# A change to a kernel

A Trainium2 kernel in raw Bass. Each change is traced through the code before it is run; then its result is given, and at the end why.

## The inputs

From the reference program:

~~~python
kernel_name = 'mk_xattn_ffn_d2_seqx_r8_7acc7f'
~~~

The reference program's inputs, by name, type and shape:

~~~text
x: float32 [8, 256, 128]
ctx_1024: float32 [8, 256, 128]
mask_Bx16xS2_ik1: int32 [8, 16, 256]
L0_xattn_Wq: float32 [128, 128]
L0_xattn_bq: float32 [128]
L0_xattn_Wk: float32 [128, 128]
L0_xattn_bk: float32 [128]
L0_xattn_Wv: float32 [128, 128]
L0_xattn_bv: float32 [128]
L0_ffn_W_router: float32 [128, 8]
L0_ffn_b_router: float32 [8]
L0_ffn_W1: float32 [8, 128, 512]
L0_ffn_b1: float32 [8, 512]
L0_ffn_W2: float32 [8, 512, 128]
L0_ffn_b2: float32 [8, 128]
L1_xattn_w_q: float32 [1024, 128]
L1_xattn_w_k: float32 [1024, 128]
L1_xattn_w_v: float32 [1024, 128]
L1_xattn_w_o: float32 [128, 1024]
L1_ffn_W_gate: float32 [128, 8]
L1_ffn_Wg: float32 [8, 128, 352]
L1_ffn_Wu: float32 [8, 128, 352]
L1_ffn_Wd: float32 [8, 352, 128]
~~~

## The kernel

This version passes the check below. Parts that the changes do not touch are left out, as marked.

~~~python
from contextlib import ExitStack
import numpy as np
import concourse.bass as bass
import concourse.mybir as mybir
from concourse.alu_op_type import AluOpType as ALU
F32, F32R, BF16 = mybir.dt.float32, mybir.dt.float32r, mybir.dt.bfloat16
I32, U32 = mybir.dt.int32, mybir.dt.uint32
ACT = mybir.ActivationFunctionType
AX = mybir.AxisListType.X
P = 128
B, S, D, H = 8, 256, 128, 16
QT = S // P
T = B * S
TT = T // P
# ... lines 15 to 18 left out
M1 = H // 2
E, TOPK = 8, 2
F0, F1 = 512, 352
C0 = F0 // P
C1 = -(-F1 // P)
FP1 = C1 * P
# ... lines 25 to 31 stand in the diff
NOWHERE = 5000
EPS = 1e-5
MASKED0 = float(2 ** 30)
MASKED1 = 1e30
BANK0 = (5, 4, 4, 5)
# ... lines 37 to 42 stand in the diff
W1_AT = (7, 8, 17)
# ... lines 44 to 50 stand in the diff
_b = {}
_n = 0
for _name, _w in (("tri", P), ("ones", P), ("ident", P), ("causal", 2 * P), ("selk", G * P), ("selq", G * P),
# ... lines 54 to 57 left out
def constants():
# ... lines 59 to 67 left out
    f[:, slice(*_c["region"])] = np.arange(E) * REGION
    f[:, slice(*_c["lots"])] = np.arange(T // P) * P
    order = np.concatenate([np.arange(NA), np.arange(NB_), np.arange(NS)])
    f[:, slice(*_c["order"])] = order
# ... lines 72 to 77 stand in the diff
    b[:, slice(*_b["ones"])] = 1
    b[:, slice(*_b["ident"])] = np.eye(P)
    b[:, slice(*_b["causal"])] = np.tile(np.where(p[None, :] > p[:, None], -MASKED1, 0), (1, 2))
# ... lines 81 to 87 left out
def program(nc, a, out):
    xs = [nc.dram_tensor(f"dispatch{n}", (ROWS, PAY), F32, kind="Internal").ap() for n in range(2)]
    yc = [nc.dram_tensor(f"results{n}", (TOPK * T, D), F32, kind="Internal").ap() for n in range(2)]
    with ExitStack() as ctx:
        def sb(name, shape, dt=F32):
            return ctx.enter_context(nc.sbuf_tensor(name, shape, dt))
        ps = ctx.enter_context(nc.psum_tensor("ps", [P, 8, 512], F32))
# ... lines 95 to 100 left out
        wo1 = sb("wo1", [P, M1, D])
# ... lines 102 to 132 left out
        cnt = sb("cnt", [1, E])
        ntl = sb("ntl", [1, E])
        dbl = sb("dbl", [1, E])
        sgl = sb("sgl", [1, E])
        ends = sb("ends", [1, 3, E + 1])
        taken = sb("taken", [1, 2, E + 1])
# ... lines 139 to 146 stand in the diff
        rec0 = sb("rec0", [P, QT, H])
        att0 = sb("att0", [P, QT, H, DK0])
        chib = sb("chib", [P, 2, S], F32R)
# ... lines 150 to 156 left out
        def cst(name):
            return cf[:, slice(*_c[name])]
# ... lines 159 to 162 left out
        dest = cst("dest").rearrange("p (t c) -> p t c", c=TOPK)
# ... lines 164 to 170 left out
        mx0 = work[:, 14336:14848].rearrange("p (g t n) -> p g t n", g=2, t=QT)
        scratch = ybuf[0:1, :, :, :, :].rearrange("p r c t d -> p (r c t d)")
# ... lines 173 to 179 stand in the diff
        v0 = work[:, 0:2048].rearrange("p (r t h n) -> p r t h n", r=2, t=QT, h=H)
        pt0 = work[:, 2048:12288].rearrange("p (h n) -> p h n", h=PT)
# ... lines 182 to 188 left out
        ot1 = work[:, 15360:17408].rearrange("p (m n) -> p m n", m=M1)
# ... lines 190 to 201 left out
        once = """consts_in bias_in xa_in xb_in wv_in wr_in wo_in b1_in b2_in mask_in
            wqk_in wqk_hi wqk_split w2_in wd_in
            cb_ready mask_clear mask_ones mask_ready half_set v0_clear v0_ready bias_chain bias_ready blank_set slots_blank0 slots_blank1
            idle_set qk_chi v_evac a_psum a_max mt_psum qm_ready b_psum b_exp ot_psum o_rec o_mul mx_clear seen_set
            s_psum s_max s_nb s_exp s_rec s_norm pt_psum pt_evac v1_evac op_psum wl_hi wl_split fin_in0 fin_in1 fin_in2 fin_in3 fin_one fin_sum fin_diag fin_psum fin_half out_done
            ctx_in0 ctx_in1 ctx_in2 w1p_in0 w1p_in1 passed_sp passed_ve passed_po ln0_stats rs0_ready ve_chain rs0_var""".split()
        twice = dict(ctx_hi=B, ctx_split=B, ln_stats0=0, ln_stats1=4 * B, rs_chain0=0, rs_chain1=B, rs_ready0=0, rs_ready1=B, xn_ready=B, xt_psum=B, x_hi=B, x_split=B,
# ... lines 209 to 215 stand in the diff
            twice.update({f"xe_in{k}": 16 * len(range(k, NU, 4)), f"we_in{k}": 16 * len(range(k, NU, 4)), f"es_out{k}": 16 * sum(1 + (u < ND) for u in range(k, NU, 4))})
        s = {n: ctx.enter_context(nc.semaphore(n)) for n in [*once, *twice]}
        def after(l, name, count):
            return s[name], count + l * twice[name]
# ... lines 220 to 222 left out
        def no(b):
            return 2 * b[0] + b[1]
# ... lines 225 to 274 left out
        def lanes(u):
            return 2 if u < ND else 1
# ... lines 277 to 292 stand in the diff
        def final_banks(q):
            return ps[:, 1 + 2 * q:3 + 2 * q, 0:D] if q < 3 else ps[:, 0:8:7, 0:D]
        @block.sync
        def _(sp):
# ... lines 297 to 299 left out
            sp.dma_start(ct[:, 0, :], a["ctxT"][:, 0:S]).then_inc(s["ctx_in0"], 16)
            sp.dma_start(cbi[:, :], a["cb"]).then_inc(s["cb_ready"], 16)
            sp.dma_start(wv0[:, :], a["wv0"]).then_inc(s["wv_in"], 16)
            sp.dma_start(ct[:, 1, :], a["ctxT"][:, S:2 * S]).then_inc(s["ctx_in1"], 16)
            sp.dma_start(x_sb[:, 4:TT, :], a["x"][4 * P:T, :].rearrange("(t p) d -> p t d", p=P)).then_inc(s["xb_in"], 16)
# ... lines 305 to 308 left out
            sp.dma_start(wo1[:, :, :], a["wo1"]).then_inc(s["wo_in"], 16)
            sp.dma_start(ct[:, 2, :], a["ctxT"][:, 2 * S:3 * S]).then_inc(s["ctx_in2"], 16)
# ... lines 311 to 332 left out
            sp.wait_ge(s["wqk_split"], 1)
            for w in range(2):
# ... lines 335 to 346 stand in the diff
                    sp.wait_ge(*after(l, "e_h", ups(l, t - 3)))
                m = 2 * F1 if l else F0
                src = a["wgu" if l else "w1"][:, bass.ds(expert(words[-1], t) * m, m)]
                sp.dma_start(w_up[:, k, 0:m], src).then_inc(s[f"we_in{k}"], 16)
            def tiles(l):
                words = []
                sp.wait_ge(s["table_ready"], tables(l, 0))
                for k in range(2):
                    sp.wait_ge(*after(l, f"sent{k}", 16 * QT * TOPK * (B - 2) // 2))
                if l == 0:
                    for k in range(2):
                        sp.wait_ge(s[f"slots_blank{k}"], 16 * (E + 1))
# ... lines 359 to 367 stand in the diff
                    tile(l, t, words)
            def results(l, c):
                for ch in range(TOPK):
                    src = yc[l][ch * T:(ch + 1) * T, :].rearrange("(p t) d -> p t d", p=P)[:, QT * no(c):QT * (no(c) + 1), :]
                    sp.dma_start(ybuf[:, par(c), ch, :, :], src).then_inc(s[f"y_in{par(c)}"], 16)
            def all_out(l):
                for k in range(4):
                    sp.wait_ge(*after(l, f"es_out{k}", outs(NU - 4 + k)))
# ... lines 376 to 383 left out
            sp.dma_start(w_dn[:, 0:E * C1 * D], a["wd"]).then_inc(s["wd_in"], 16)
# ... lines 385 to 393 left out
            for q in range(4):
# ... lines 395 to 397 left out
                sp.dma_start(dst, x_sb[:, q * TT // 4:(q + 1) * TT // 4, :]).then_inc(s["out_done"], 16)
            sp.wait_ge(s["out_done"], 64)
        @block.tensor
        def _(pe):
# ... lines 402 to 412 left out
            def project0(c, u):
# ... lines 414 to 428 left out
                for gi in range(2):
# ... lines 430 to 433 left out
                    mm = pe.matmul(o, sel[:, g * P:(g + 1) * P], maskb[:, no(c), :], start=False, stop=True)
                mm.then_inc(s["qk_psum"], 1)
            def values0(c, free):
                pe.wait_ge(*free)
                for t in range(QT):
                    o = ps[:, 5, t * P:(t + 1) * P]
                    pe.matmul(o, ct[:, ring(0, c), t * P:(t + 1) * P], wv0[:, :], start=True, stop=False)
                    mm = pe.matmul(o, cstb("ones"), cstb("bv"), start=False, stop=True)
                mm.then_inc(s["v_psum"], 1)
            def scores0(b, r):
# ... lines 444 to 452 left out
                for t in range(QT):
                    if ahead(b, 0):
                        for e in range(2):
                            g, j = divmod(2 * r + e, HB)
                            rows = slice(32 * j, 32 * j + 32)
# ... lines 458 to 495 left out
            def transpose_t2(l, b, free):
                if free:
                    pe.wait_ge(*free)
                pe.wait_ge(*after(l, "pay_ready", no(b) + 1))
                for t in range(QT):
                    tr = pe.transpose(m[:, t * P:(t + 1) * P], pay[:, par(b), t, 0, 0:D], ident)
                tr.then_inc(s["t2_psum"], 1)
            def logits(l, b, free):
                if free:
                    pe.wait_ge(*free)
                pe.wait_ge(*after(l, "t2_evac", no(b) + 1))
                for t in range(QT):
                    o = lg_at(l, b)[:, t * E:(t + 1) * E]
                    mm = pe.matmul(o, xnt[:, t * P:(t + 1) * P], wr[:, l, :], start=True, stop=bool(l), skip_group_check=True)
                    if l == 0:
                        mm = pe.matmul(o, cstb("ones"), cstb("br"), start=False, stop=True, skip_group_check=True)
                mm.then_inc(s["lg_psum"], 1)
            def prefix(l, b, free):
                if free:
                    pe.wait_ge(*free)
                pe.wait_ge(*after(l, "hots_done", no(b) + 1))
                if l == 0 and no(b) == 0:
                    pe.wait_ge(s["seen_set"], 1)
                pe.wait_ge(*after(l, "seen_done", 2 * no(b)))
                tri, ones = cstb("tri"), cstb("ones")
                at = pfx_at(l, b)
                pe.matmul(at[:, 0:QT * E], ones, seen[:, par(b), None, :].broadcast_to([P, QT, E]), start=True, stop=False,
                          skip_group_check=True)
                pe.matmul(at[:, 0:QT * E], tri, hots[:, :, :], start=False, stop=True, skip_group_check=True)
                mm = pe.matmul(at[:, E:QT * E], ones, hots[:, 0, :], start=False, stop=True, skip_group_check=True)
                if no(b) >= B - 3:
                    o = at[:, QT * E:(QT + 1) * E]
                    pe.matmul(o, ones, seen[:, par(b), :], start=False, stop=False, skip_group_check=True)
                    for t in range(QT):
                        mm = pe.matmul(o, ones, hots[:, t, :], start=False, stop=(t == QT - 1), skip_group_check=True)
                mm.then_inc(s["pfx_psum"], 1)
            def body0(b):
# ... lines 533 to 565 left out
                if has2:
                    if behind:
                        free = (s["o_mul"], no(d) + 1)
                    else:
                        free = (s["qm_ready"], 2 * no(b) + 2) if here else None
# ... lines 571 to 592 left out
            def last0(b):
# ... lines 594 to 601 left out
                pe.wait_ge(*after(0, "hp_done", no(d2) + 1))
# ... lines 603 to 615 left out
                transpose_t2(0, d, None)
                scores0(b, 7)
# ... lines 618 to 639 stand in the diff
                tile_down(0, 2)
                tile_in(0, 4)
                tile_up(0, 4)
# ... lines 643 to 645 left out
            def tile_in(l, t):
                if first_in_word(t):
                    pe.wait_ge(s["table_ready"], tables(l, t))
                    words.append(word_of(pe, l, t))
                chosen.append(expert(words[-1], t))
                pe.wait_ge(*after(l, f"xe_in{t % 4}", 16 * (t // 4 + 1)))
                if t:
                    pe.wait_ge(*after(l, "e_xt", t))
                if t and split(t - 1):
                    pe.wait_ge(*after(l, "e_xl", t - NA - 1))
                for k in range(lanes(t)):
                    tr = pe.transpose(ps[:, 0, k * P:(k + 1) * P], xt[:, t % 4, k, 0:D], ident)
                tr.then_inc(s["e_x"], 1)
            def up(l, u, half_, c, bank, c0):
                n, ff = lanes(u) * P, F1 if l else F0
                f = min(P, ff - c * P)
                cols = slice(half_ * ff + c * P, half_ * ff + c * P + f)
                if split(u):
                    for k, (i, j) in enumerate(((0, 0), (0, 1), (1, 0))):
                        mm = pe.matmul(ps[0:f, bank, c0:c0 + n], wsp[l][:, u % 2, i, cols], exs[:, u % 2, j, :], start=(k == 0), stop=(k == 2))
# ... lines 666 to 668 left out
            def tile_up(l, u, parts=(0, 1)):
# ... lines 670 to 675 left out
                if l == 0:
# ... lines 677 to 679 left out
                    for c in range(2 * parts[0], 2 * parts[-1] + 2):
                        mm = up(l, u, 0, c, h_banks(u)[c // 2], (c % 2) * S)
# ... lines 682 to 690 left out
            def tile_down(l, u, parts=(0, 1)):
                cc, ff = (C1, F1) if l else (C0, F0)
                if u == 0:
                    pe.wait_ge(s["wd_in" if l else "w2_in"], 16)
                pe.wait_ge(*after(l, "e_htev", ups(l, u + 1)))
                if l == 0:
                    pe.wait_ge(*after(l, "e_hta", u + 1))
                if u:
                    pe.wait_ge(*after(l, "e_yev", u))
                e = chosen[NU * l + u]
                for k in parts[:lanes(u)]:
                    for c in range(cc):
                        f = min(P, ff - c * P)
                        mm = pe.matmul(y_at(l, u)[:, k * P:(k + 1) * P], ht[0:f, u % 2, c, k * P:(k + 1) * P],
                                       w_dn[0:f, bass.ds(e * (cc * D) + c * D, D)], start=(c == 0), stop=(c == cc - 1))
                if parts[:lanes(u)][-1] == lanes(u) - 1:
                    mm.then_inc(s["e_y"], 1)
# ... lines 708 to 719 left out
            words = []
# ... lines 721 to 738 left out
            def project1(c, u, bank=7):
# ... lines 740 to 744 left out
                for k in range(2):
                    for n, (i, j) in enumerate(((0, 0), (1, 0), (0, 1))):
                        mm = pe.matmul(ps[:, bank, k * S:(k + 1) * S], w1p[:, w, i, (mm_ + k) * P:(mm_ + k + 1) * P],
# ... lines 748 to 753 left out
            def values1(c, n, free, bank=7):
# ... lines 755 to 757 left out
                for k, (i, j) in enumerate(((0, 0), (1, 0), (0, 1))):
                    mm = pe.matmul(ps[:, bank, :], hl[:, par(c), 1, i, t * P:(t + 1) * P], w1p[:, 2, j, hf * 512:(hf + 1) * 512],
                                   start=(k == 0), stop=(k == 2))
                mm.then_inc(s["v_psum"], 1)
            def masks1(b, pp, first):
                if not (first and pp < 2):
                    pe.wait_ge(s["s_exp"], 8 * no(b) + pp - 1)
                for e in range(2):
                    bank = ps[:, 2 * (pp % 2) + e, :]
                    pe.matmul(bank[:, 0:3 * P].rearrange("p (c n) -> p c n", c=3)[:, 0:3:2, :], cstb("ident"),
                              cstb("causal").rearrange("p (c n) -> p c n", c=2), start=True, stop=True,
                              skip_group_check=True)
# ... lines 770 to 793 left out
            def mix1(b, pp, first):
# ... lines 795 to 798 left out
                if pp % 2 == 0 and not (first and pp == 0):
                    pe.wait_ge(*after(1, "pv_evac", 4 * no(b) + pp // 2))
                c0 = (pp % 2) * S
                for e in range(2):
                    pe.matmul(ps[64 * e:64 * e + 64, 6, c0:c0 + S], v1[:, par(b), 0, (2 * pp + e) * DK1:(2 * pp + e + 1) * DK1],
                              pt1[:, pp % 2, e, 0:S], start=True, stop=False, skip_group_check=True)
                for e in range(2):
                    mm = pe.matmul(ps[64 * e:64 * e + 64, 6, c0 + P:c0 + S],
# ... lines 807 to 821 stand in the diff
            pe.wait_ge(*after(0, "e_yev", NU))
            def qk(c, u):
# ... lines 824 to 957 left out
            def epilogue1(b):
                d, full = off(b, -1), (0, 1, 2)
# ... lines 960 to 963 left out
                turn1(b, 6, False)
                prefix(1, d, None)
# ... lines 966 to 989 stand in the diff
                    tile_up(1, t, full)
                    tile_down(1, t - 1)
                tile_down(1, NA - 1)
            pipeline(prologue1, body1, epilogue1)
            pe.wait_ge(*after(1, "hp_done", B))
            later_tiles(1)
            pe.wait_ge(*after(1, "x_add", 2 * B))
            pe.wait_ge(*after(1, "e_yev", NU))
# ... lines 998 to 1000 left out
            for q in range(4):
                pe.wait_ge(s["fin_diag"], q + 1)
                pe.wait_ge(s[f"fin_in{q}"], 16 * TOPK)
                for i in range(2):
                    for ch in range(TOPK):
                        mm = pe.matmul(final_banks(q)[:, i, :], diag[:, 2 * q + i, ch, :], yfin[:, ch, 4 * q + 2 + i, :],
                                       start=False, stop=(ch == TOPK - 1))
                mm.then_inc(s["fin_psum"], 1)
        @block.scalar
        def _(act):
# ... lines 1011 to 1013 left out
            def x_high(l, c, bank=7):
                act.wait_ge(*after(l, "xt_psum", no(c) + 1))
                act.activation(hl[:, par(c), 0, 0, :], ps[:, bank, 0:S], ACT.Copy).then_inc(s["x_hi"], 1)
            def low_base(c, u):
# ... lines 1018 to 1020 left out
                act.activation(base0[u % 2], ps[:, BANK0[u], :], ACT.Identity,
                               scale=cst("ck" if w else "cq")).then_inc(s["qk_chi"], 1)
# ... lines 1023 to 1039 left out
            def t2_out(l, b):
                act.wait_ge(*after(l, "t2_psum", no(b) + 1))
                act.activation(xnt[:, :], m[:, 0:S], ACT.Copy).then_inc(s["t2_evac"], 1)
# ... lines 1043 to 1072 left out
            def last0(b):
                d = off(b, -1)
                for r in range(R0):
# ... lines 1076 to 1081 left out
                        take_out0(b, 0)
                    if r == 6:
# ... lines 1084 to 1092 stand in the diff
                copy_x(0, 4)
                relus(4)
                weight_exp(0)
            words, chosen = [], []
            def copy_x(l, t):
                n = lanes(t) * P
                act.wait_ge(*after(l, "e_x", t + 1))
                if t >= 2:
                    act.wait_ge(*after(l, "e_h", ups(l, t - 1)))
                dst = exs[:, t % 2, 0, :] if split(t) else ex[:, t % 2, 0:n]
                act.activation(dst, ps[:, 0, 0:n], ACT.Copy).then_inc(s["e_xt"], 1)
                if split(t):
                    m = 2 * F1 if l else F0
                    act.wait_ge(*after(l, f"we_in{t % 4}", 16 * (t // 4 + 1)))
                    act.activation(wsp[l][:, t % 2, 0, 0:m], w_up[:, t % 4, 0:m], ACT.Copy).then_inc(s["e_wh"], 1)
            def relu(u):
                n = lanes(u) * P
                if first_in_word(u):
                    act.wait_ge(s["table_ready"], tables(0, u))
# ... lines 1112 to 1120 left out
            def relus(u):
                act.wait_ge(s["table_ready"], tables(0, u))
# ... lines 1123 to 1133 left out
            def silu(u, c):
                n, r, f = lanes(u) * P, u % 2, wide_of(c)
                act.wait_ge(*after(1, "e_h", C1 * u + c + 1))
                if u >= 2:
                    act.wait_ge(*after(1, "e_htev", C1 * (u - 2) + c + 1))
                act.activation(sg[0:f, r, c, 0:n], ps[0:f, gate_bank(u, c), 0:n], ACT.Silu).then_inc(s["e_hs"], 1)
# ... lines 1140 to 1233 left out
            def last1(b):
# ... lines 1235 to 1246 left out
                t2_out(1, d)
                take_out1(b, 1)
# ... lines 1249 to 1262 stand in the diff
                        silu(t, c)
            pipeline(prologue1, body1, epilogue1)
            copy_x(1, NA)
# ... lines 1266 to 1271 left out
            for k in range(4):
                act.wait_ge(*after(1, f"es_out{k}", outs(NU - 4 + k)))
# ... lines 1274 to 1280 left out
        def _(ve):
# ... lines 1282 to 1313 left out
            def norm_out(l, b):
                if no(b) >= 2:
                    ve.wait_ge(*after(l, f"sent{par(b)}", 16 * QT * TOPK * half(b)))
                normalise(l, b, 1, lambda t: pay[:, par(b), t, 0, 0:D], "pay_ready", after(l, "rs_ready1", no(b) + 1))
# ... lines 1318 to 1354 left out
            def choose(l, b, parts=range(4)):
# ... lines 1356 to 1370 left out
                if 3 in parts:
                    ve.wait_ge(*after(l, "hot_done", n + 1))
                    need(ve, *after(l, "seen_done", 2 * n))
                    ve.tensor_tensor(hots[:, :, :], hot[:, :, 0, :], hot[:, :, 1, :], ALU.add).then_inc(s["hots_done"], 1)
            def weight_gap(l):
                ve.wait_ge(*after(l, "top_done", 2 * B))
                ve.tensor_tensor(dlt[:, :], top[:, :, 1], top[:, :, 0], ALU.subtract).then_inc(s["diff_done"], 1)
            def weigh(l):
                w = wts[:, l, :, :]
                ve.wait_ge(*after(l, "exp_done", 1))
                ve.tensor_scalar(den[:, :], edl[:, :], 1.0, None, ALU.add).then_inc(s["wts_den"], 1)
# ... lines 1382 to 1384 left out
                ve.tensor_tensor(w[:, :, 1], edl[:, :], w[:, :, 0], ALU.mult).then_inc(s["wts_done"], 1)
                ve.wait_ge(*after(l, "wts_done", 1))
            def place(l, b, parts=(0, 1)):
                n = no(b)
                if 0 in parts:
                    ve.wait_ge(*after(l, "pfx_psum", n + 1))
                    if n in (B - 3, B - 1):
                        step(l, ve.tensor_tensor(cnt[:, :], totals(l, b), cst("region")[one, :], ALU.subtract))
                    pos = pfx_at(l, b)[:, 0:QT * E].rearrange("p (t e) -> p t e", t=QT)
                    ve.tensor_tensor(hp[:, :, :, :], hot[:, :, :, :], pos[:, :, None, :].broadcast_to([P, QT, TOPK, E]),
                                     ALU.mult).then_inc(s["hp_done"], 1)
                if 1 in parts:
                    ve.wait_ge(*after(l, "hp_done", n + 1))
                    with nc.allow_low_precision(reason="slots are whole numbers"):
                        ve.tensor_reduce(sloti[:, par(b), :, :], hp[:, :, :, :], AX, ALU.add).then_inc(s["slot_ready"], 1)
            def totals(l, b):
                return pfx_at(l, b)[0:1, QT * E:(QT + 1) * E]
            one = slice(0, 1)
            steps = [0, 0]
            def step(l, op):
                steps[l] += 1
                op.then_inc(s["table"], 1)
# ... lines 1407 to 1422 stand in the diff
                    step(l, ve.tensor_tensor(wholes[:, :, :], cnt[:, :, None].broadcast_to([1, E, 8]),
                                             cst("wholes")[one, None, :].broadcast_to([1, E, 8]), ALU.is_ge))
                    step(l, ve.tensor_reduce(dbl[:, :], wholes[:, :, :], AX, ALU.add))
                    step(l, ve.tensor_tensor_scan(ends[:, 2, 1:E + 1], cst("one8")[one, :], dbl[:, :], 0.0, ALU.mult, ALU.add))
                if 1 in parts:
                    step(l, ve.tensor_scalar(ends[:, 2, 1:E + 1], ends[:, 2, 1:E + 1], float(NA), None, ALU.min))
# ... lines 1429 to 1484 stand in the diff
                link(ve.scalar_tensor_tensor(out=x, in0=h, scalar=cst("part1")[split3, :], in1=x, op0=ALU.mult, op1=ALU.add))
                link(ve.tensor_copy(h, x))
                ve.scalar_tensor_tensor(out=o, in0=h, scalar=cst("part2")[split3, :], in1=x, op0=ALU.mult,
                                        op1=ALU.add).then_inc(s["bias_ready"], 1)
# ... lines 1489 to 1521 left out
            def last0(b):
# ... lines 1523 to 1530 left out
                added0(d)
                stats(0, d, 1)
# ... lines 1533 to 1552 stand in the diff
                take_y(0, 4)
            def copy_x0(t):
                ve.wait_ge(s["e_x"], t + 1)
                ve.tensor_copy(ex[:, t, :], ps[:, 0, 0:S]).then_inc(s["e_xt"], 1)
            words, chosen = [], []
# ... lines 1558 to 1567 left out
            def pick(u):
                if first_in_word(u):
                    words.append(word_of(ve, 0, u))
                chosen.append(expert(words[-1], u))
            def gate(u, c):
                n, r, f = lanes(u) * P, u % 2, wide_of(c)
                ve.wait_ge(*after(1, "e_hs", C1 * u + c + 1))
                if u >= 2:
                    ve.wait_ge(*after(1, "e_y", u - 1))
                ve.tensor_tensor(ht[0:f, r, c, 0:n], sg[0:f, r, c, 0:n], ps[0:f, gate_bank(u, c), S:S + n],
                                 ALU.mult).then_inc(s["e_htev"], 1)
            def gates(u):
                for c in range(C1):
                    gate(u, c)
            def split_low(l, u):
# ... lines 1583 to 1586 left out
                ve.tensor_tensor(exs[:, u % 2, 1, :], ps[:, 0, 0:S], exs[:, u % 2, 0, :], ALU.subtract).then_inc(s["e_xl"], 1)
                ve.wait_ge(*after(l, "e_wh", u - NA))
                ve.tensor_tensor(wsp[l][:, u % 2, 1, 0:m], w_up[:, u % 4, 0:m], wsp[l][:, u % 2, 0, 0:m], ALU.subtract).then_inc(s["e_wl"], 1)
# ... lines 1590 to 1596 stand in the diff
                    ve.wait_ge(*after(l, f"es_out{u % 4}", outs(u - 4)))
                if l == 0:
                    b2 = b2_bc[:, None, bass.ds(chosen[u] * D, D)].broadcast_to([P, n, D])
                    ve.tensor_tensor(ye[:, u % 4, 0:n, :], y, b2, ALU.add).then_inc(s["e_yev"], 1)
                else:
                    ve.tensor_copy(ye[:, u % 4, 0:n, :], y).then_inc(s["e_yev"], 1)
            ve.memset(idle[:, :], 0.0).then_inc(s["idle_set"], 1)
            ve.memset(whichp[:, :], 0.0).then_inc(s["mx_clear"], 1)
            ve.memset(ends[:, :, :], 0.0).then_inc(s["mx_clear"], 1)
            ve.memset(taken[:, :, :], 0.0).then_inc(s["mx_clear"], 1)
# ... lines 1607 to 1610 left out
            for part in range(2):
                for k in range(4):
                    stats0(k, part)
                ve.wait_ge(s["ln0_stats"], 4 * (part + 1))
# ... lines 1615 to 1619 left out
            ve.tensor_tensor(wqk[:, :, 1, :], stage[:, 0, :].rearrange("p (w n) -> p w n", w=2), wqk[:, :, 0, :],
                             ALU.subtract).then_inc(s["wqk_split"], 1)
# ... lines 1622 to 1748 left out
            def last1(b):
# ... lines 1750 to 1779 left out
                recip1(b, 6, False)
                norm_out(1, d)
# ... lines 1782 to 1811 stand in the diff
            enter1((0, 1))
            norm_in(1, (0, 1), False)
# ... lines 1814 to 1829 left out
            for q in range(4):
                ve.wait_ge(s[f"fin_in{q}"], 16 * TOPK)
# ... lines 1832 to 1840 left out
        def _(po):
# ... lines 1842 to 1850 left out
            def inverse_root(l, c, z):
                at = slice(QT * no(c), QT * no(c) + QT)
# ... lines 1853 to 1896 left out
            po.tensor_scalar(seen[:, 0, :], cst("region"), 1.0 / P, None, ALU.mult).then_inc(s["seen_set"], 1)
            context_split(0, (0, 1))
            norm_in0((0, 1))
            rows = blank[:, :].rearrange("p (n d) -> p n d", d=PAY)
# ... lines 1901 to 2012 left out
            po.tensor_scalar(seen[:, 0, :], cst("region"), 1.0 / P, None, ALU.mult).then_inc(s["seen_set"], 1)
# ... lines 2014 to 2078 left out
~~~

## The check

Each version is built for the chip and then run in the instruction-level simulator with its race detector on. The run must end, and the outputs must be finite and agree with the reference within bounds. A version can fail by a data race, a semaphore race, a deadlock, NaN or inf, wrong values, a read of memory that it has not written, or a refusal by the build. The simulator fills memory that was never written with NaN and refuses most reads of bytes that still belong to an earlier tile.

## Change 1, to the kernel above

~~~diff
--- before.py
+++ after.py
@@ -25,7 +25,7 @@
 NA, NB_, NS = 5, 10, 9
 ND = NA + NB_
 NU = ND + NS
-WORDS = 2 + 5
+WORDS = 2 + 3 + 3
 REGION = T + P
 ROWS = E * REGION + 2 * P
 PAY = D + 1
@@ -37,6 +37,7 @@
 HBANK = ((1, 4), (2, 3))
 SC0 = float(DK0) ** -0.5
 PT = 5 * HB
+TABLE = 2 + 12 + 3 + 12 + 15
 R0 = H // 2
 LEAD = 6
 SC1 = float(DK1) ** -0.5
@@ -44,7 +45,7 @@
 _c = {}
 _n = 0
 for _name, _w in (("ident", P), ("cq", 1), ("ck", 1), ("part1", 1), ("part2", 1), ("one8", E),
-                  ("choice", E), ("region", E), ("lots", T // P), ("order", NU), ("step", NU), ("wholes", T // (2 * P)), ("dest", TT * TOPK)):
+                  ("choice", E), ("region", E), ("lots", T // P), ("order", NU), ("step", NU), ("wholes", T // (2 * P)), ("dest", TT * TOPK), ("eights", 4)):
     _c[_name] = (_n, _n + _w)
     _n += _w
 CF = _n
@@ -72,6 +73,7 @@
     f[:, slice(*_c["wholes"])] = (np.arange(T // (2 * P)) + 1) * 2 * P
     f[:, slice(*_c["step"])] = order * np.where(np.arange(NU) < ND, 2 * P, P)
     dest = TT * p[:, None, None] + np.arange(TT)[None, :, None] + T * np.arange(TOPK)[None, None, :]
+    f[:, slice(*_c["eights"])] = 8.0 ** np.arange(4)
     f[:, slice(*_c["dest"])] = dest.reshape(P, -1)
     b = np.zeros((P, CB), np.float32)
     b[:, slice(*_b["tri"])] = p[:, None] < p[None, :]
@@ -139,8 +141,8 @@
         gone = sb("gone", [1, E])
         skip = sb("skip", [1, 2, E])
         whichp = sb("whichp", [1, 4 * WORDS])
-        which = [whichp[:, 0:NA], whichp[:, 8:8 + NU - NA]]
-        packf = sb("packf", [1, WORDS])
+        which = [whichp[:, 0:NA], whichp[:, 8:8 + NB_], whichp[:, 20:20 + NS]]
+        packm = sb("packm", [1, 4 * WORDS])
         before = sb("before", [1, NU])
         tile_e = sb("tile_e", [1, 2, WORDS], I32)
         tile_row = sb("tile_row", [1, 2, NU], I32)
@@ -173,7 +175,7 @@
         lots = scratch[:, 0:E * T // P].rearrange("p (e n) -> p e n", e=E)
         wholes = scratch[:, 128:128 + E * 8].rearrange("p (e n) -> p e n", e=E)
         past = scratch[:, 256:256 + NU * E].rearrange("p (n e) -> p n e", e=E)
-        pastn = scratch[:, 640:640 + NU * E].rearrange("p (n e) -> p n e", e=E)
+        pastn = scratch[:, 640:640 + NU * (E + 1)].rearrange("p (n e) -> p n e", e=E + 1)
         wqk = ra[:, 0:2048].rearrange("p (w l n) -> p w l n", w=2, l=2)
         qb = ra[:, 2048:4096].rearrange("p (r g n) -> p r g n", r=2, g=G)
         kb = ra[:, 4096:6144].rearrange("p (r g n) -> p r g n", r=2, g=G)
@@ -209,7 +211,7 @@
                      qk_psum=4 * B, qk_ready=4 * B, v_psum=B, pv_psum=4 * B, pv_evac=2 * B, x_add=B,
                      pay_ready=B, pay_dest=2 * B, pay_copy=B, t2_psum=B, t2_evac=B, lg_psum=B, top_done=2 * B, idx_done=2 * B,
                      hot_done=B, hots_done=B, seen_done=2 * (B - 1), diff_done=1, exp_done=1, wts_den=1, wts_one=1, wts_done=1, pfx_psum=B,
-                     hp_done=B, slot_ready=B, sent0=256, sent1=256, table=42, table_ready=2,
+                     hp_done=B, slot_ready=B, sent0=256, sent1=256, table=TABLE, table_ready=3,
                      e_x=NU, e_xt=NU, e_wh=NB_ - 1, e_xl=NB_ - 1, e_wl=NB_ - 1, e_h=NU, e_hs=0,
                      e_htev=NU, e_hta=NU, e_y=NU, e_yev=NU, e_dst=NU, comb_one=B, comb=B, y_in0=128, y_in1=128)
         for k in range(4):
@@ -277,16 +279,16 @@
         def outs(u):
             return 16 * sum(lanes(n) for n in range(u % 4, u + 1, 4))
         def place_in_word(t):
-            return divmod(t if t < NA else t - NA + 8, 4)
+            return divmod(t if t < NA else t - NA + 8 if t < ND else t - ND + 20, 4)
         def word_of(eng, l, t):
             w = place_in_word(t)[0]
             return eng.value_load(tile_e[0:1, l, w:w + 1], min_val=0, max_val=8 ** 4 - 1)
         def expert(word, t):
             return (word >> (3 * place_in_word(t)[1])) & 7
         def first_in_word(t):
-            return t == NA or place_in_word(t)[1] == 0
+            return place_in_word(t)[1] == 0
         def tables(l, t):
-            return 2 * l + (1 if t < NA else 2)
+            return 3 * l + (1 if t < NA else 2 if t < ND else 3)
         def final_rows(ch, q):
             src = yc[1][ch * T:(ch + 1) * T, :].rearrange("(p t) d -> p t d", p=P)[:, q * TT // 4:(q + 1) * TT // 4, :]
             return src, yfin[:, ch, q * TT // 4:(q + 1) * TT // 4, :]
@@ -335,12 +337,20 @@
                 sp.dma_start(stage[:, w, :], a["w1p"][:, w * 1024:(w + 1) * 1024]).then_inc(s[f"w1p_in{w}"], 16)
             def tile(l, t, words):
                 k, n = t % 4, lanes(t)
+                if t == NA:
+                    weights(l, t, words)
+                    for k_ in range(2):
+                        sp.wait_ge(*after(l, f"sent{k_}", 16 * QT * TOPK * B // 2))
                 if t >= 4:
                     sp.wait_ge(*after(l, "e_x", t - 3))
                     sp.wait_ge(*after(l, "e_dst", t - 3))
                 row = sp.value_load(tile_row[0:1, l, t:t + 1], min_val=0, max_val=ROWS - 2 * P)
                 src = xs[l][bass.ds(row, n * P), :].rearrange("(t p) d -> p t d", p=P)
                 sp.dma_start(xt[:, k, 0:n, :], src).then_inc(s[f"xe_in{k}"], 16)
+                if t != NA:
+                    weights(l, t, words)
+            def weights(l, t, words):
+                k = t % 4
                 if first_in_word(t):
                     words.append(word_of(sp, l, t))
                 if t >= 4:
@@ -359,9 +369,9 @@
                 for t in range(NA):
                     tile(l, t, words)
                 sp.wait_ge(s["table_ready"], tables(l, NA))
-                for k in range(2):
-                    sp.wait_ge(*after(l, f"sent{k}", 16 * QT * TOPK * B // 2))
                 for t in range(NA, NU):
+                    if t == ND:
+                        sp.wait_ge(s["table_ready"], tables(l, ND))
                     if l == 0 and t == 11:
                         sp.wait_ge(s["wl_split"], 1)
                         sp.dma_start(stage[:, 0, :], a["w1p"][:, 2048:3072]).then_inc(s["w1p_in0"], 16)
@@ -618,22 +628,21 @@
                 pe.wait_ge(s["o_mul"], no(d) + 1)
                 tile_in(0, 0)
                 logits(0, d, None)
-                tile_up(0, 0, (0,))
                 mix0(b, 3)
-                tile_up(0, 0, (1,))
                 prefix(0, d, after(0, "idx_done", 2 * no(d) + 2))
                 tile_in(0, 1)
                 untranspose0(b)
+                tile_up(0, 0)
                 tile_up(0, 1)
-                pe.wait_ge(s["o_mul"], no(b) + 1)
-                tile_down(0, 0)
-                tile_in(0, 2)
                 pe.wait_ge(*after(0, "hp_done", no(d) + 1))
                 transpose_t2(0, b, None)
+                tile_in(0, 2)
                 logits(0, b, None)
-                tile_up(0, 2, (0,))
+                pe.wait_ge(s["o_mul"], no(b) + 1)
+                tile_down(0, 0, (0,))
                 prefix(0, b, after(0, "idx_done", 2 * no(b) + 2))
-                tile_up(0, 2, (1,))
+                tile_down(0, 0, (1,))
+                tile_up(0, 2)
                 tile_down(0, 1)
                 tile_in(0, 3)
                 tile_up(0, 3)
@@ -807,15 +816,15 @@
                                    v1[:, par(b), 1, (2 * pp + e) * DK1:(2 * pp + e + 1) * DK1],
                                    pt1[:, pp % 2, e, S:3 * P], start=False, stop=True, skip_group_check=True)
                 mm.then_inc(s["pv_psum"], 1)
-            def output1(b, free, bank=7, parts=range(QT)):
+            def output1(b, free, bank=7, parts=range(QT), pairs=range(M1)):
                 if free:
                     pe.wait_ge(*free)
-                pe.wait_ge(*after(1, "pv_evac", 4 * no(b) + 4))
+                pe.wait_ge(*after(1, "pv_evac", 4 * no(b) + pairs[-1] // 2 + 1))
                 for t in parts:
-                    for k in range(M1):
+                    for k in pairs:
                         mm = pe.matmul(ps[:, bank, t * P:(t + 1) * P], ot1[:, k, t * P:(t + 1) * P], wo1[:, k, :],
-                                       start=(k == 0), stop=(k == M1 - 1))
-                if t == QT - 1:
+                                       start=(k == 0 and t == parts[0]), stop=(k == M1 - 1), skip_group_check=True)
+                if parts[-1] == QT - 1 and pairs[-1] == M1 - 1:
                     mm.then_inc(s["op_psum"], 1)
             pe.wait_ge(s["wl_split"], 3)
             pe.wait_ge(s["wo_in"], 16)
@@ -966,24 +975,30 @@
                 pe.wait_ge(s["s_exp"], 8 * no(b) + 7)
                 pe.wait_ge(*after(1, "hp_done", no(d)))
                 tile_in(1, 0)
-                tile_up(1, 0, (0,))
                 mix1(b, 6, False)
                 turn1(b, 7, False)
-                tile_up(1, 0, (1,))
+                pe.wait_ge(*after(1, "hp_done", no(d) + 1))
+                early, late = (0, 1, 2, 3, 4, 5), (6, 7)
+                output1(b, after(1, "t2_evac", no(d) + 1), 7, (0,), early)
                 mix1(b, 7, False)
-                tile_up(1, 0, (2,))
+                for k in early:
+                    pe.matmul(ps[:, 7, P:S], ot1[:, k, P:S], wo1[:, k, :], start=False, stop=False, skip_group_check=True)
+                pe.wait_ge(*after(1, "pv_evac", 4 * no(b) + 4))
+                for t in range(QT):
+                    for k in late:
+                        mm = pe.matmul(ps[:, 7, t * P:(t + 1) * P], ot1[:, k, t * P:(t + 1) * P], wo1[:, k, :], start=False,
+                                       stop=(k == M1 - 1), skip_group_check=True)
+                mm.then_inc(s["op_psum"], 1)
+                tile_up(1, 0, full)
                 tile_in(1, 1)
-                pe.wait_ge(*after(1, "hp_done", no(d) + 1))
-                output1(b, after(1, "t2_evac", no(d) + 1))
+                transpose_t2(1, b, None)
+                tile_down(1, 0, (0,))
+                logits(1, b, None)
+                tile_down(1, 0, (1,))
+                prefix(1, b, after(1, "idx_done", 2 * no(b) + 2))
                 tile_up(1, 1, full)
-                tile_down(1, 0, (0,))
-                transpose_t2(1, b, None)
-                tile_down(1, 0, (1,))
-                logits(1, b, None)
                 tile_in(1, 2)
-                tile_up(1, 2, (0,))
-                prefix(1, b, after(1, "idx_done", 2 * no(b) + 2))
-                tile_up(1, 2, (1, 2))
+                tile_up(1, 2, full)
                 tile_down(1, 1)
                 for t in range(3, NA):
                     tile_in(1, t)
@@ -1084,9 +1099,9 @@
                         t2_out(0, d)
                 take_out0(b, 1)
                 relus(0)
+                t2_out(0, b)
+                copy_x(0, 2)
                 relus(1)
-                copy_x(0, 2)
-                t2_out(0, b)
                 relus(2)
                 copy_x(0, 3)
                 relus(3)
@@ -1249,14 +1264,13 @@
             def epilogue1(b):
                 take_out1(b, 2)
                 copy_x(1, 0)
-                silu(0, 0)
-                silu(0, 1)
                 take_out1(b, 3)
-                silu(0, 2)
+                for c in range(C1):
+                    silu(0, c)
                 copy_x(1, 1)
+                t2_out(1, b)
                 for c in range(C1):
                     silu(1, c)
-                t2_out(1, b)
                 for t in range(2, NA):
                     copy_x(1, t)
                     for c in range(C1):
@@ -1407,16 +1421,20 @@
                 ve.wait_ge(*after(l, "table", steps[l]))
             def wide(ap, n):
                 return ap[:, None, :].broadcast_to([1, n, E])
-            def pack_words(l, at, w):
-                for j in range(4):
-                    part = whichp[:, 4 * w.start + j:4 * w.stop:4]
-                    if j == 0:
-                        step(l, ve.tensor_copy(packf[:, w], part))
-                    else:
-                        step(l, ve.scalar_tensor_tensor(out=packf[:, w], in0=part, scalar=float(8 ** j), in1=packf[:, w],
-                                                        op0=ALU.mult, op1=ALU.add))
-                ve.tensor_copy(tile_e[:, l, w], packf[:, w]).then_inc(s["table_ready"], 1)
-                ve.wait_ge(s["table_ready"], tables(l, at))
+            def packed(w):
+                cols = [t[:, 4 * w.start:4 * w.stop].rearrange("p (w j) -> p w j", j=4) for t in (whichp, packm)]
+                eights = cst("eights")[one, None, :].broadcast_to([1, w.stop - w.start, 4])
+                return ve.scalar_tensor_tensor(out=cols[1], in0=cols[0], scalar=float(E - 1), in1=eights, op0=ALU.min, op1=ALU.mult)
+            def words_of(l, w):
+                parts = packm[:, 4 * w.start:4 * w.stop].rearrange("p (w j) -> p w j", j=4)
+                with nc.allow_low_precision(reason="packed numbers are whole"):
+                    return ve.tensor_reduce(tile_e[:, l, w], parts, AX, ALU.add)
+            def begin(l, op):
+                steps[l] += 1
+                op.then_inc(s["table"], 1)
+            def publish(l, t, op):
+                op.then_inc(s["table_ready"], 1)
+                ve.wait_ge(s["table_ready"], tables(l, t))
             def first_table(l, parts):
                 n, order = NA, cst("order")[one, 0:NA, None].broadcast_to([1, NA, E])
                 if 0 in parts:
@@ -1429,56 +1447,63 @@
                     step(l, ve.tensor_tensor(taken[:, 0, 0:E], ends[:, 2, 1:E + 1], ends[:, 2, 0:E], ALU.subtract))
                     step(l, ve.tensor_scalar(skip[:, 0, :], taken[:, 0, 0:E], -2.0 * P, float(REGION), ALU.mult, ALU.add))
                 if 2 in parts:
+                    begin(l, ve.tensor_copy(pastn[:, 0:NU, E], cst("step")[one, :]))
                     step(l, ve.tensor_tensor(past[:, 0:n, :], order, wide(ends[:, 2, 1:E + 1], n), ALU.is_ge))
-                    step(l, ve.tensor_tensor(pastn[:, 0:n, :], past[:, 0:n, :], wide(skip[:, 0, :], n), ALU.mult))
-                    step(l, ve.tensor_reduce(which[0], past[:, 0:n, :], AX, ALU.add))
+                    begin(l, ve.tensor_reduce(which[0], past[:, 0:n, :], AX, ALU.add))
+                    step(l, ve.tensor_tensor(pastn[:, 0:n, 0:E], past[:, 0:n, :], wide(skip[:, 0, :], n), ALU.mult))
                 if 3 in parts:
-                    step(l, ve.tensor_reduce(before[:, 0:n], pastn[:, 0:n, :], AX, ALU.add))
-                    step(l, ve.tensor_tensor(tile_row[:, l, 0:n], cst("step")[one, 0:n], before[:, 0:n], ALU.add))
-                    pack_words(l, 0, slice(0, 2))
-            def later_table(l, part):
-                lists = ((0, slice(NA, ND), NB_), (1, slice(ND, NU), NS))
+                    begin(l, packed(slice(0, 2)))
+                    with nc.allow_low_precision(reason="rows are whole numbers"):
+                        step(l, ve.tensor_reduce(tile_row[:, l, 0:n], pastn[:, 0:n, :], AX, ALU.add))
+                    publish(l, 0, words_of(l, slice(0, 2)))
+                if 4 in parts:
+                    begin(l, ve.scalar_tensor_tensor(out=pastn[:, NA:ND, E], in0=taken[:, 0, 0:1].broadcast_to([1, NB_]),
+                                                     scalar=2.0 * P, in1=cst("step")[one, NA:ND], op0=ALU.mult, op1=ALU.add))
+                    step(l, ve.tensor_tensor(skip[:, 0, :], taken[:, 0, 1:E + 1], taken[:, 0, 0:E], ALU.subtract))
+                    step(l, ve.tensor_scalar(skip[:, 0, :], skip[:, 0, :], 2.0 * P, float(REGION), ALU.mult, ALU.add))
+            def doubles_table(l):
+                n, at = NB_, slice(NA, ND)
+                step(l, ve.tensor_tensor(wholes[:, :, :], cnt[:, :, None].broadcast_to([1, E, 8]),
+                                         cst("wholes")[one, None, :].broadcast_to([1, E, 8]), ALU.is_ge))
+                step(l, ve.tensor_reduce(dbl[:, :], wholes[:, :, :], AX, ALU.add))
+                step(l, ve.tensor_tensor_scan(ends[:, 0, 1:E + 1], dbl[:, :], taken[:, 0, 0:E], 0.0, ALU.add, ALU.subtract))
+                step(l, ve.tensor_scalar(ends[:, 0, 1:E + 1], ends[:, 0, 1:E + 1], float(n), None, ALU.min))
+                begin(l, ve.tensor_tensor(past[:, at, :], cst("order")[one, at, None].broadcast_to([1, n, E]),
+                                          wide(ends[:, 0, 1:E + 1], n), ALU.is_ge))
+                step(l, ve.tensor_tensor(gone[:, :], ends[:, 0, 1:E + 1], ends[:, 0, 0:E], ALU.subtract))
+                begin(l, ve.tensor_reduce(which[1], past[:, at, :], AX, ALU.add))
+                step(l, ve.scalar_tensor_tensor(out=skip[:, 0, :], in0=gone[:, :], scalar=-2.0 * P, in1=skip[:, 0, :],
+                                                op0=ALU.mult, op1=ALU.add))
+                begin(l, packed(slice(2, 5)))
+                step(l, ve.tensor_tensor(pastn[:, at, 0:E], past[:, at, :], wide(skip[:, 0, :], n), ALU.mult))
+                begin(l, words_of(l, slice(2, 5)))
+                step(l, ve.tensor_reduce(before[:, at], pastn[:, at, :], AX, ALU.add))
+                publish(l, NA, ve.tensor_scalar(tile_row[:, l, at], before[:, at], float(E * REGION), None, ALU.min))
+            def singles_table(l, part):
+                n, at = NS, slice(ND, NU)
                 if part == 0:
                     step(l, ve.tensor_tensor(lots[:, :, :], cnt[:, :, None].broadcast_to([1, E, T // P]),
                                              cst("lots")[one, None, :].broadcast_to([1, E, T // P]), ALU.is_gt))
-                    ve.tensor_reduce(ntl[:, :], lots[:, :, :], AX, ALU.add).then_inc(s["table"], 1)
-                    steps[l] += 1
-                    step(l, ve.tensor_reduce(dbl[:, :], lots[:, :, :].rearrange("p e (n t) -> p e n t", t=2)[:, :, :, 1], AX, ALU.add))
-                    step(l, ve.tensor_tensor(dbl[:, :], dbl[:, :], taken[:, 0, 0:E], ALU.subtract))
-                    step(l, ve.tensor_tensor_scan(ends[:, 0, 1:E + 1], cst("one8")[one, :], dbl[:, :], 0.0, ALU.mult, ALU.add))
-                    step(l, ve.tensor_scalar(ends[:, 0, 1:E + 1], ends[:, 0, 1:E + 1], float(NB_), None, ALU.min))
-                    step(l, ve.tensor_tensor(gone[:, :], ends[:, 0, 1:E + 1], ends[:, 0, 0:E], ALU.subtract))
+                    begin(l, ve.tensor_reduce(ntl[:, :], lots[:, :, :], AX, ALU.add))
                     step(l, ve.tensor_tensor(taken[:, 1, 0:E], taken[:, 0, 0:E], gone[:, :], ALU.add))
                     step(l, ve.scalar_tensor_tensor(out=sgl[:, :], in0=taken[:, 1, 0:E], scalar=-2.0, in1=ntl[:, :],
                                                     op0=ALU.mult, op1=ALU.add))
-                elif part == 1:
-                    step(l, ve.tensor_tensor_scan(ends[:, 1, 1:E + 1], cst("one8")[one, :], sgl[:, :], 0.0, ALU.mult, ALU.add))
-                    step(l, ve.tensor_tensor(skip[:, :, :], taken[:, :, 1:E + 1], taken[:, :, 0:E], ALU.subtract))
-                    step(l, ve.tensor_scalar(skip[:, :, :], skip[:, :, :], 2.0 * P, float(REGION), ALU.mult, ALU.add))
-                    ve.scalar_tensor_tensor(out=skip[:, 0, :], in0=gone[:, :], scalar=-2.0 * P, in1=skip[:, 0, :],
-                                            op0=ALU.mult, op1=ALU.add)
+                    begin(l, ve.tensor_tensor_scan(ends[:, 1, 1:E + 1], cst("one8")[one, :], sgl[:, :], 0.0, ALU.mult, ALU.add))
+                    step(l, ve.tensor_tensor(skip[:, 1, :], taken[:, 1, 1:E + 1], taken[:, 1, 0:E], ALU.subtract))
+                    step(l, ve.tensor_scalar(skip[:, 1, :], skip[:, 1, :], 2.0 * P, float(REGION), ALU.mult, ALU.add))
                     step(l, ve.scalar_tensor_tensor(out=skip[:, 1, :], in0=sgl[:, :], scalar=-float(P), in1=skip[:, 1, :],
                                                     op0=ALU.mult, op1=ALU.add))
-                    for q, at, n in lists:
-                        op = ve.tensor_tensor(past[:, at, :], cst("order")[one, at, None].broadcast_to([1, n, E]),
-                                              wide(ends[:, q, 1:E + 1], n), ALU.is_ge)
-                    step(l, op)
-                    for q, at, n in lists:
-                        op = ve.tensor_tensor(pastn[:, at, :], past[:, at, :], wide(skip[:, q, :], n), ALU.mult)
-                    step(l, op)
                 else:
-                    ve.tensor_reduce(which[1], past[:, NA:NU, :], AX, ALU.add).then_inc(s["table"], 1)
-                    steps[l] += 1
-                    step(l, ve.tensor_reduce(before[:, NA:NU], pastn[:, NA:NU, :], AX, ALU.add))
-                    ve.tensor_scalar(which[1], which[1], float(E - 1), None, ALU.min).then_inc(s["table"], 1)
-                    steps[l] += 1
-                    step(l, ve.tensor_tensor(before[:, NA:NU], cst("step")[one, NA:NU], before[:, NA:NU], ALU.add))
-                    for q, at, n in lists:
-                        op = ve.scalar_tensor_tensor(out=before[:, at], in0=taken[:, q, 0:1].broadcast_to([1, n]), scalar=2.0 * P,
-                                                     in1=before[:, at], op0=ALU.mult, op1=ALU.add)
-                    step(l, op)
-                    step(l, ve.tensor_scalar(tile_row[:, l, NA:NU], before[:, NA:NU], float(E * REGION), None, ALU.min))
-                    pack_words(l, NA, slice(2, WORDS))
+                    begin(l, ve.scalar_tensor_tensor(out=pastn[:, at, E], in0=taken[:, 1, 0:1].broadcast_to([1, n]),
+                                                     scalar=2.0 * P, in1=cst("step")[one, at], op0=ALU.mult, op1=ALU.add))
+                    step(l, ve.tensor_tensor(past[:, at, :], cst("order")[one, at, None].broadcast_to([1, n, E]),
+                                             wide(ends[:, 1, 1:E + 1], n), ALU.is_ge))
+                    begin(l, ve.tensor_reduce(which[2], past[:, at, :], AX, ALU.add))
+                    step(l, ve.tensor_tensor(pastn[:, at, 0:E], past[:, at, :], wide(skip[:, 1, :], n), ALU.mult))
+                    begin(l, packed(slice(5, WORDS)))
+                    step(l, ve.tensor_reduce(before[:, at], pastn[:, at, :], AX, ALU.add))
+                    step(l, ve.tensor_scalar(tile_row[:, l, at], before[:, at], float(E * REGION), None, ALU.min))
+                    publish(l, ND, words_of(l, slice(5, WORDS)))
             def split_bias(cols):
                 x, h, o = brow[:, cols], browh[:, cols], brow_out[:, cols]
                 link(ve.tensor_copy(h, x))
@@ -1533,20 +1558,22 @@
                 norm_out(0, d)
                 copy_x0(0)
                 choose(0, d)
+                first_table(0, (4,))
                 place(0, d)
                 copy_x0(1)
                 attend0(b, (0, 1))
                 added0(b)
                 stats(0, b, 1)
                 norm_out(0, b)
-                take_y(0, 0)
+                pick(0)
                 choose(0, b)
                 place(0, b)
+                doubles_table(0)
+                take_y(0, 0)
                 weight_gap(0)
-                later_table(0, 0)
+                singles_table(0, 0)
                 take_y(0, 1)
-                later_table(0, 1)
-                later_table(0, 2)
+                singles_table(0, 1)
                 take_y(0, 2)
                 take_y(0, 3)
                 weigh(0)
@@ -1590,7 +1617,7 @@
             def take_y(l, u):
                 n = lanes(u)
                 y = y_at(l, u).rearrange("p (t d) -> p t d", t=n)
-                if l == 0 and u < NA:
+                if l == 0 and 0 < u < NA:
                     pick(u)
                 ve.wait_ge(*after(l, "e_y", u + 1))
                 if u >= 4:
@@ -1782,30 +1809,34 @@
                 pt_out(b, 5, False)
                 recip1(b, 7, False)
                 choose(1, d)
+                first_table(1, (4,))
             def epilogue1(b):
                 pt_out(b, 6, False)
                 place(1, off(b, -1))
                 pt_out(b, 7, False)
-                gates(0)
                 attend1(b)
                 stats(1, b, 1)
+                gate(0, 0)
+                gate(0, 1)
+                norm_out(1, b)
+                gate(0, 2)
+                choose(1, b)
+                place(1, b)
+                doubles_table(1)
                 gate(1, 0)
                 gate(1, 1)
-                norm_out(1, b)
+                take_y(1, 0)
                 gate(1, 2)
-                take_y(1, 0)
-                choose(1, b)
-                place(1, b)
                 weight_gap(1)
-                later_table(1, 0)
+                singles_table(1, 0)
                 gates(2)
                 take_y(1, 1)
-                later_table(1, 1)
-                later_table(1, 2)
+                singles_table(1, 1)
                 for u in range(3, NA):
                     gates(u)
                     take_y(1, u - 1)
                 take_y(1, NA - 1)
+                assert steps == [TABLE, TABLE]
             enter1((0, 0))
             norm_in(1, (0, 0), False)
             x_low(1, (0, 0))
~~~

### Trace

1. The hunks, in order.
 - Constants: `WORDS` goes 7 to 8. `TABLE` = 44 replaces 42. The constant `eights` is added.
 - SBUF and scratch: `which` becomes three lists, `packm` replaces `packf`, and `pastn` gains a ninth column.
 - Semaphores: `table=TABLE`, `table_ready=3`. `place_in_word`, `first_in_word` and `tables` follow.
 - Sync queue: `tile` is split into `tile` and `weights`. The `sent` waits move to t == NA, and a third table wait is added at ND.
 - Tensor: the layer 0 tail is reordered. `output1` gains `pairs`, and the layer 1 epilogue is reordered (banks 6, 7).
 - Scalar: `t2_out`, `copy_x`, `relus` and `silu` are reordered.
 - Vector: table code becomes `first_table`, `doubles_table`, `singles_table`; `pick(0)` moves, and the epilogues are reordered.

2. Words and lists. List 0 has columns 0:5 in words 0:2. List 1 has 8:18 in words 2:5 (columns 8:20). List 2 has 20:29 in words 5:8 (columns 20:32). Tile 5 maps to 8, word 2 slot 0; tile 15 maps to 20, word 5 slot 0; tile 23 maps to 28, word 7 slot 0. `first_in_word` is true at each of those. `whichp` is memset over all 32 columns, so padding is zero. `packed` writes `packm` before `words_of` reads it. These agree.

3. Scratch size. `ybuf[0:1]` with r, c, t, d of 2, 2, 2, 128 gives 1024 floats. `pastn` ends at 640 + 24*9 = 856. It fits, and starts past `past`, which ends at 448.

4. Does the count of `table` reach 44 per layer? `place` gives 2. `first_table` parts 0 to 3 give 3 + 3 + 4 + 2 = 12. Part 4 gives 3. `doubles_table` gives wholes, dbl, scan, min, past, gone, which, skip, packed, pastn, words, before = 12. `singles_table` gives 8 + 7 = 15. The sum is 44, so the new assert holds and layer 1's base is right.

5. Does `begin` without a wait leave a Vector read-after-write open? The Trainium skill's VectorE page says a same-engine dependency is not made safe by the drain. In `doubles_table`, `begin(past)` is followed by `step(gone)`, whose wait covers both increments before `which[1]` reads `past`. `begin(packed)` is followed by `step(pastn)` before `words_of`, and `begin(words_of)` by `step(before)` before `publish`. In the singles, `packed` is covered by two steps before `words_of`. In part 2, the copy into `pastn[:, :, E]` is covered by `step(past)`. All close.

6. Build rules: the integer-output reductions sit under `allow_low_precision`, as `sloti` does. `eights` broadcasts to [1, w, 4], matching `cols`. The scan takes [1, 8] operands. Nothing here is refused.

7. Sync queue. At t = 5, `weights` runs first, then both `sent` waits, then the row load; `t != NA` prevents a second append. The weight wait is `e_h` for tile 1, which the Tensor queue reaches without the later tables. Tiles 15 on are behind `tables(l, ND)` = 3l + 3. No cycle appears.

8. Layer 1 output in bank 7. `early` is pairs 0 to 5, wait `pv_evac` 4b + 3, the third two-pair copy. Start is set only at k = 0, t = 0. The Trainium skill's PSUM page says that clears the bits of the whole bank in the written quadrants, so columns P:S overwrite at their first matmul with `start=False` and then accumulate. `op_psum` is incremented once, after the last late matmul. `mix1` between uses bank 6. This closes.

9. Layer 1 ordering. `mix1(b, 7)` needs `pt_out(7)`, which follows `place(1, d)`, whose prefix was issued earlier. `transpose_t2(1, b)` needs `norm_out`, behind gates 0,0 and 0,1, whose `tile_up(1, 0)` precedes it. `tile_down(1, 0)` needs gate(0, 2), after `norm_out`. `logits` needs `t2_out(1, b)`, after `copy_x(1, 1)`, after `tile_in(1, 1)`. No loop.

10. Layer 0 ordering. `t2_out(0, b)` now precedes `copy_x(0, 2)`, as transpose precedes `tile_in(0, 2)`. `pick(0)` comes before `take_y(0, 0)`, which then skips it by `0 < u`. `take_y(0, 0)` follows `doubles_table`; `tile_down(0, 0)` does not wait for it. This holds.

11. Does `doubles_table` count the same tiles as before? Removed: `lots` tests `cnt > 128*n`, and `dbl` sums the odd n, so a double is counted whenever cnt > 128 + 256k. A remainder of 129 to 255 became one double. Added: `cnt >= wholes`, with `wholes` = 256, 512, ..., so only full 256-row tiles count. A remainder of 129 to 255 is no longer a double.

12. Where do those rows go? `sgl = ntl - 2*taken[1]`. For cnt = 500: ntl = 4. Before, dbl = 2 and sgl = 0. Now dbl = 1 and sgl = 2. For cnt = 530: ntl = 5, dbl = 2, sgl = 1 both ways.

13. Is the singles list long enough? `NS` = 9. There are T*TOPK = 4096 rows over 8 experts. Old singles: one per odd ntl, at most 8, or ntl total minus 30, at most 39 - 30 = 9. The list was sized for exactly that. Now each expert needs one single for a remainder of 1 to 128 and two for 129 to 255. The total is 8 plus the number of experts with large remainders, less exact multiples. For counts 480, 500, 505, 510, 515, 520, 530, 536 (sum 4096), four need two: 12 singles against 9. It fits only if, bar exact multiples, at most one expert has a large remainder.

14. What follows for the excess? `order` in the singles list stops at 8, so the tenth single is never made a tile. Its rows are never run through the experts and their `yc[l]` rows never written by any printed store. `results` then loads every row of `yc[0]` into `ybuf` for the combination into x. `yc` is an Internal DRAM tensor; no printed line fills it beforehand, so those rows hold NaN. Spare doubles do not help: they clamp to `E * REGION`.

15. Weighing. Synchronisation, packing, counts and PSUM flags close on the printed lines. The fault is the table's content: doubles counted by full tiles while the nine singles were sized for the other rule. The actual routing counts are not printed, so a lucky draw remains possible, though rare. The forecast is results rows never stored, with NaN reaching the combination; finite wrong values are the alternative if those DRAM bytes are finite.

Verdict before the run: it produces NaN or inf (chance of passing: 12 in 100).

### Result

The version produced NaN or inf.

~~~text
NonfiniteError: results0 has 1920 nan elements, 5.859375%
~~~

## Trying a fix

Steps 11 to 14 found this fault. `results0` is `yc[0]`; 1920 NaN at 5.859375% imply 32768 elements, one `results` load of P*QT*D, with 15 rows of D = 128 unwritten. The repair restores room for remainders above 128 in `doubles_table`; `first_table` needs full tiles.

~~~diff
--- before.py
+++ after.py
@@ -1464,6 +1464,7 @@
             def doubles_table(l):
                 n, at = NB_, slice(NA, ND)
+                odd = cst("lots")[one, 1:T // P:2]
                 step(l, ve.tensor_tensor(wholes[:, :, :], cnt[:, :, None].broadcast_to([1, E, 8]),
-                                         cst("wholes")[one, None, :].broadcast_to([1, E, 8]), ALU.is_ge))
+                                         odd[:, None, :].broadcast_to([1, E, 8]), ALU.is_gt))
                 step(l, ve.tensor_reduce(dbl[:, :], wholes[:, :, :], AX, ALU.add))
                 step(l, ve.tensor_tensor_scan(ends[:, 0, 1:E + 1], dbl[:, :], taken[:, 0, 0:E], 0.0, ALU.add, ALU.subtract))
~~~

The odd entries of `lots` are 128, 384 and so on to 1920, so a remainder above 128 takes a double. Below fifteen doubles each expert leaves at most one single; at fifteen, at most 39 - 30 = 9 remain, which is `NS`. The number of table steps stays at 44 and no scratch is added. The remaining risks are the strided broadcast and a layer 1 fault that the early stop hid, since its reordered epilogue had not finished. Chance of passing: 83 in 100.

The patched version passed the check.

The pass confirms that the new threshold lets the tile lists cover the rows in the drawn routing, with both layers run to the end; the patched version was not run on a chip. Other routings rest on the arithmetic in the forecast, which takes the five places of the first list as filled; `cnt` at batch B - 3 covers 3072 rows, and over eight experts these hold at least five full tiles. The patch cures the count and adds no wait. It gives up only the full-tile test in `doubles_table`; the rest of the rewrite stays.

## Why change 1 failed

The decisive rule comes from the code: the tile lists must cover every routed row, whatever the counts. Before the change, `later_table` let a remainder of more than half a double tile take a double, and the singles list was sized for that. The full-tile test is sound in `first_table`, which runs on partial counts and leaves the rest to the later lists; `doubles_table` runs on final counts.

By the code a chip would skip the same rows and combine whatever that DRAM held (not run).

The trace in hindsight. The forecast before the run was right. Step 11 decided it by comparing the two double counts, and steps 12 to 14 carried it to missing singles and unwritten rows. Recounted: the eight sample counts sum to 4096, and four have remainders 224, 244, 249 and 254, which gives 12 singles against 9; `table` sums to 44; `pastn` ends at 856. Step 3 assumes the shape of `ybuf`, whose allocation is left out, and step 15's "though rare" is a guess about unprinted routing. The runs settle two doubts: the drawn routing did overflow the lists, and the rows not stored did hold NaN. The patched version keeps the rest of the rewrite, so the synchronisation that steps 5 and 7 to 10 closed passed the simulator.

To carry over. When a table rewrite changes a tile-count threshold, recount with remainders on both sides of the old and the new threshold whether the fixed-length lists downstream still cover every row, especially when a test valid for partial counts is reused on final ones.
